# A change to a kernel

A Trainium2 kernel in raw Bass. Each change is traced through the code before it is run; then its result is given, and at the end why.

## The inputs

From the reference program:

~~~python
kernel_name = 'mk_xattn_ffn_d4_seqx_r8_e36f10'
~~~

The reference program's inputs, by name, type and shape:

~~~text
x: float32 [4, 256, 512]
ctx_4096: float32 [4, 64, 512]
L0_xattn_Wq: float32 [1536, 512]
L0_xattn_Wk: float32 [384, 512]
L0_xattn_Wv: float32 [384, 512]
L0_xattn_Wo: float32 [512, 1536]
L0_ffn_w_gate: float32 [1376, 512]
L0_ffn_w_up: float32 [1376, 512]
L0_ffn_w_down: float32 [512, 1376]
L1_ffn_A_w: float32 [512, 512]
L1_ffn_B_w: float32 [512, 512]
L1_ffn_Wq_w: float32 [16, 512]
L1_ffn_keys: float32 [64, 16]
L2_xattn_Wq: float32 [512, 512]
L2_xattn_bq: float32 [512]
L2_xattn_Wk: float32 [512, 512]
L2_xattn_bk: float32 [512]
L2_ffn_gate_w: float32 [513, 3]
L2_ffn_gate_b: float32 [3]
L2_ffn_w1: float32 [3, 512, 512]
L2_ffn_b1: float32 [3, 512]
L2_ffn_w2: float32 [3, 512, 512]
L2_ffn_b2: float32 [3, 512]
L3_xattn_wq: float32 [512, 512]
L3_xattn_wk: float32 [128, 512]
L3_xattn_wv: float32 [128, 512]
L3_xattn_wo: float32 [512, 512]
L3_xattn_ln_w: float32 [512]
L3_ffn_w1: float32 [1376, 512]
L3_ffn_w2: float32 [1376, 512]
L3_ffn_w3: float32 [512, 1376]
~~~

## The kernel

This version passes the check below. Parts that the changes do not touch are left out, as marked.

~~~python
import concourse.bass as bass
from concourse import mybir
from contextlib import ExitStack
import numpy as np
FP32 = mybir.dt.float32
F32R = mybir.dt.float32r
INT32 = mybir.dt.int32
ALU = mybir.AluOpType
ACT = mybir.ActivationFunctionType
AX = mybir.AxisListType
P = 128
B, S, D = 4, 256, 512
CTX = 64
TOK = B * S
TILES = TOK // P
KT = D // P
HALF = TOK // 2
TPH = TILES // 2
BPH = B // 2
TPB = S // P
H0, G0, HD0 = 16, 4, 96
HPG = H0 // G0
# ... lines 23 to 28 left out
MOE = 3
H3, KV3, HD3 = 32, 8, 16
HPC = P // HD3
REP3 = H3 // KV3
PAIRS = HPC // 2
# ... lines 34 to 48 left out
    steps = []
# ... lines 50 to 61 left out
def schedule(only=None):
    steps = []
# ... lines 64 to 68 left out
    for n in range(len(units) + PV_LAG):
# ... lines 70 to 79 left out
        if n < len(units):
            s, j = n // per, n % per
            if s < last_stage:
# ... lines 83 to 85 left out
                if j == late + 1:
                    steps.append(("kc0", s + 1))
            if s >= 1 and j in (3, 4):
                steps += [("o0", s - 1, i) for i in (2 * j - 6, 2 * j - 5)]
            if s < last_stage and j >= 5:
                steps += [("q0", s + 1, h) for h in ((0, 1), (2,), (3,))[j - 5]]
# ... lines 92 to 99 left out
    steps += [("o0", last_stage, i) for i in range(TPH)] + [("stats", 1, 1)]
# ... lines 101 to 103 left out
    steps += [("up0", 0, 0), ("turn", 1, 1), ("up0", 0, 1)]
    steps += [("up0", f, hf) for f in range(1, half_f) for hf in range(2)]
    steps += [("down0", 0, t) for t in range(TILES)]
    steps += [("up0", f, hf) for f in range(half_f, FT) for hf in range(2)]
# ... lines 108 to 130 left out
    steps += [("scores1", 2, 0), ("scores1", 2, 1), ("turn", 4, 1), ("pv1", 2, 0), ("scores1", 2, 2),
              ("pv1", 2, 1), ("stats", 5, 0), ("scores1", 2, 3), ("pv1", 2, 2), ("turn", 5, 0), ("pv1", 2, 3),
              ("stats", 5, 1)]
    if only == 5:
# ... lines 135 to 142 stand in the diff
                steps.append(("hid2", e + 1, t // 2, t % 2))
            steps.append(("out2", e, t))
            if e == MOE - 1 and t == TPH - 1:
                steps.append(("stats", 6, 0))
# ... lines 147 to 149 left out
    steps += [("k3", c) for c in range(KT)] + [("v3", b) for b in range(B)]
    steps += [("q3", 0, 0), ("turn", 6, 1)] + [("q3", c, 0) for c in range(1, KT)] + [("q3", c, 1) for c in range(KT)]
    units = [(b, c) for b in range(B) for c in range(KT)]
    steps.append(("keys3", 0, *units[0]))
    for n in range(len(units) + 2):
        if n < len(units):
            steps.append(("scores3", n, *units[n]))
# ... lines 157 to 160 left out
        if n < len(units):
            steps.append(("values3", n, *units[n]))
        if 1 <= n <= len(units):
            steps.append(("turn3", n - 1, *units[n - 1]))
# ... lines 165 to 173 left out
        return steps
    steps += [("up3", 0, 0), ("turn", 7, 1), ("up3", 0, 1)]
    steps += [("up3", f, hf) for f in range(1, half_f) for hf in range(2)]
    steps += [("down3", 0, t) for t in range(TILES)]
# ... lines 178 to 184 stand in the diff
def with_background(steps, first, last, jobs):
    a = next(i for i, s in enumerate(steps) if s[0] == first)
    z = max(i for i, s in enumerate(steps) if s[0] == last)
    total = sum(WEIGHT.get(s[0], 0) for s in steps[a:z])
    out, at, spent = list(steps[:a]), 0, 0.0
    for s in steps[a:z]:
        spent += WEIGHT.get(s[0], 0)
# ... lines 192 to 196 left out
LAYER_STAGES = {"layer0": ("v0", "k0", "kc0", "q0", "scores0", "turn0", "pv0", "o0", "up0", "down0"),
                "layer1": ("scores1", "turn1", "pv1", "router1", "route1", "z1", "zt1", "b1"),
                "layer2": ("k2", "m2", "c2", "gate2", "strength", "choice", "hid2", "out2", "bq"),
                "layer3": ("k3", "v3", "q3", "scores3", "turn3", "pv3", "o3", "up3", "down3")}
SHARED = {f"{stage}_{kind}": f"{layer}_{kind}" for layer, stages in LAYER_STAGES.items() for stage in stages
          for kind in ("product", "high", "low", "added")}
# ... lines 203 to 206 left out
        self.sems, self.count, self.at = {}, {}, {}
        self.bank, self.bank_of, self.user, self.last_step = 0, {}, {}, {}
# ... lines 209 to 213 left out
    def mark(self, name, key, by=1):
        shared = SHARED.get(name, name)
        self.count[shared] = self.count.get(shared, 0) + by
        self.at[name, key] = self.count[shared]
        return self.sem(name), by
    def when(self, name, key):
        return self.sem(name), self.known.at[name, key] if self.known else 1
# ... lines 221 to 229 left out
def build(nc, a, out, known, only=None):
    ctx = ExitStack()
    with ctx:
        sig = Signals(nc, ctx, known)
# ... lines 234 to 258 left out
        q0 = sb("q0", [HD0, 2, 2, HPG, HALF], F32R, s0)
        k0 = sb("k0", [HD0, 2, 2, BPH, KEYS0], F32R, s0)
        v0 = sb("v0", [P, 2, TPH + BPH, G0 * HD0], F32R, s0)
# ... lines 262 to 302 left out
        one = sb("one", [P, P], FP32, l)
        row0 = sb("row0", [P, P], FP32, l)
# ... lines 305 to 308 left out
        gt = sb("gt", [P, 12, TILES], FP32, l)
        fl = sb("fl", [P, 2, MOE, TILES], FP32, l)
        fb = sb("fb", [P, 2, MOE, TILES], FP32, l)
        cf = sb("cf", [P, MOE, TILES], FP32, l)
        ra = sb("ra", [P, 4, TILES], FP32, l)
        l.close()
        l = ExitStack()
        q3 = sb("q3", [P, 2, KT, TOK], F32R, l)
        kd3 = sb("kd3", [P, 2, 2, HPC, CTX], F32R, l)
        vd3 = sb("vd3", [P, 2, 2, PAIRS, P], F32R, l)
        kr3 = sb("kr3", [P, 2, KT, B * CTX], F32R, l)
        v3 = sb("v3", [CTX, 2, B, KV3 * HD3], F32R, l)
# ... lines 321 to 434 left out
        steps = []
# ... lines 436 to 500 left out
        def _(sp):
            sp.dma_start(x[:, 0:TPH], a["x"][:, 0:TPH]).then_inc(*sig.mark("x_loaded0", 0, 16))
            sp.dma_start(x[:, TPH:], a["x"][:, TPH:]).then_inc(*sig.mark("x_loaded1", 0, 16))
            def load_chunk(i):
# ... lines 505 to 512 left out
                for n, (ix, src) in enumerate(loads):
                    dst = view if ix == (slice(None),) else view[:, ix[0]]
                    sp.dma_start(dst, src).then_inc(*sig.mark(f"weight_staged{i % 2}", i, 16))
            nf_src = (a["L3_w1"], a["L3_w2"])
            def nf_rows(m, f):
# ... lines 518 to 522 left out
                src = nf_src[m][f * P:f * P + w] if m < 2 else a["L3_w3"][:, f * D:f * D + n]
                sp.dma_start(nf_w[0:w, i % 2, 0:n], src).then_inc(*sig.mark(f"nf4_rows{i % 2}", (m, f), 16))
            def nf_turned(m):
                for i, dst in enumerate((nf_max[m], nf_rcp[m])):
                    sp.wait_ge(*sig.when("nf4_turned", (m, i)))
                    sp.dma_start(dst, nf_t[0:88, i]).then_inc(*sig.mark(f"nf4_maxima_stored{i}", m, 16))
            def broadcast_rows(dst_tile, src, m, f):
                w = fwidth(f)
                pairs = []
                if m < 2:
                    for ph in range(2):
                        rows = src[f * 8:f * 8 + 8, 0:w].rearrange("(k two) n -> two k n", two=2)[ph]
                        dst = dst_tile[64 * ph:64 * ph + 64, 0:KT * w].rearrange("p (k n) -> p k n", k=KT)
# ... lines 536 to 548 left out
            def nf_load(n, m, f):
# ... lines 550 to 558 left out
                src = turned_src[m].rearrange("(k p) n -> p k n", p=P)[:, :, f * P:f * P + w] if m < 2 \
                    else a["L3_w3T"][f * P:f * P + w]
                dst = nf_w[0:rows, n % 2, 0:size]
                dst = dst.rearrange("p (k n) -> p k n", k=KT) if m < 2 else dst
                sp.dma_start(dst, src).then_inc(*sig.mark(f"nf4_weights{n % 2}", n, 16))
                for dst, src in broadcast_rows(nf_a[:, n % 2], nf_max[m], m, f) + broadcast_rows(nf_r[:], nf_rcp[m], m, f):
                    sp.dma_start(dst, src).then_inc(*sig.mark(f"nf4_weights{n % 2}", n, 16))
# ... lines 566 to 588 left out
        def _(pool):
# ... lines 590 to 594 left out
            def small_loads(when, pairs):
                for w in when:
                    pool.wait_ge(*sig.when(*w))
                for name, dst, src in pairs:
                    pool.dma_start(dst, src).then_inc(*sig.mark(f"loaded_{name}", 0, 16))
# ... lines 600 to 621 left out
            def hid2(e, c, hf):
                pool.wait_ge(*sig.when("h2_high", (e, c, hf)))
                i = (e * KT + c) * 2 + hf
                cs = slice(hf * HALF, (hf + 1) * HALF)
                g.tensor_tensor(h2[:, e % 2, 1, c, cs], hf2[:, i % 2], h2[:, e % 2, 0, c, cs].bitcast(FP32),
                                ALU.subtract).then_inc(*sig.mark("h2_low", (e, c, hf)))
            def keys3(n, b, c):
# ... lines 629 to 631 left out
                if n >= 2:
                    pool.wait_ge(*sig.when("scores3_product", (n - 2, TPB - 1)))
                for part in range(2):
                    ins = g.tensor_tensor(kd3[:, n % 2, part],
                                          kr3[:, part, c, b * CTX:(b + 1) * CTX].bitcast(FP32).unsqueeze(1).broadcast_to((P, HPC, CTX)),
                                          hm3[:].unsqueeze(2).broadcast_to((P, HPC, CTX)), ALU.mult)
                ins.then_inc(*sig.mark("keys3", n))
            for s in steps:
                kind, args = s[0], s[1:]
                if kind == "split":
                    split(*args)
                elif kind == "keys3":
                    keys3(*args)
                elif kind == "nf":
                    nf(*args)
                elif kind == "hid2":
                    hid2(*args)
                elif kind == "scores1" and args == (1, 0):
# ... lines 650 to 652 left out
                elif kind == "stats" and args == (5, 1):
                    pool.wait_ge(*sig.when("pv1_product", (2, B - 1, 1)))
                    pool.wait_ge(*sig.when("x_done", (5, 1)))
                    small_loads([], [("b1c", b1c[:], a["L2_b1"]),
                                     ("b2b", b2b[:], a["L2_b2"][0:2].partition_broadcast(P)),
                                     ("gwf", gwf[:, :, 0:MOE], a["L2_gw"][0:D].rearrange("(k p) n -> p k n", p=P)),
                                     ("gwr", gwr[:, 0:MOE], a["L2_gw"][D].partition_broadcast(P)),
                                     ("gbr", gbr[:, 0:MOE], a["L2_gb"].partition_broadcast(P))])
                    g.memset(gwf[:, :, MOE:4], 0.0).then_inc(*sig.mark("pool_gate", "pad"))
                    for n, t in (("vis", vis), ("txt", txt), ("one", one), ("row0", row0)):
                        g.memset(t[:], 1.0).then_inc(*sig.mark("pool_gate", n))
                    g.memset(p8[:], -1.0).then_inc(*sig.mark("pool_gate", "p8"))
                    pool.wait_ge(*sig.when("pool_gate", "row0"))
                    for n, t, base_, mult in (("visf", vis, VISION - 1, -1), ("txtf", txt, -VISION, 1), ("row0f", row0, 0, -1)):
                        g.affine_select(out=t[:], in_=t[:], compare_op=ALU.is_ge, fill=0.0, base=base_,
                                        pattern=[[0, P]], channel_multiplier=mult).then_inc(*sig.mark("pool_gate", n))
                elif kind == "out2" and args == (1, 0):
                    small_loads([("out2_added", (0, TILES - 1))], [("b2last", b2b[:, 0], a["L2_b2"][2].partition_broadcast(P))])
                elif kind == "stats" and args == (6, 1):
                    pool.wait_ge(*sig.when("out2_product", (MOE - 1, TILES - 1)))
# ... lines 673 to 676 left out
                    g.affine_select(out=hm3[:], in_=hm3[:], compare_op=ALU.is_ge, fill=0.0, base=0,
                                    pattern=[[-HD3, HPC]], channel_multiplier=1).then_inc(*sig.mark("pool_head", "b"))
                    pool.wait_ge(*sig.when("pool_head", "b"))
                    g.affine_select(out=hm3[:], in_=hm3[:], compare_op=ALU.is_ge, fill=0.0, base=HD3 - 1,
                                    pattern=[[HD3, HPC]], channel_multiplier=-1).then_inc(*sig.mark("head_mask", 0))
                    g.memset(vd3[:].bitcast(FP32), 0.0).then_inc(*sig.mark("vd3_clear", 0))
        @block.scalar
        def _(act):
            sc = nc.scalar
            def high(stage, key, dst, src, product=None, func=ACT.Copy, **kw):
                act.wait_ge(*sig.when(*(product or (f"{stage}_product", key))))
                sc.activation(dst, src, func, **kw).then_inc(*sig.mark(f"{stage}_high", key))
# ... lines 689 to 696 left out
            def turn(layer, hf):
                for c in range(KT):
                    key = (layer, hf, c)
                    dst = xT[:, 0, c, hf * HALF:(hf + 1) * HALF]
# ... lines 701 to 716 left out
            def scores0(n, s, bl, h):
# ... lines 718 to 724 left out
            def turn0(n, s, bl, h):
# ... lines 726 to 732 left out
            def pv0(n, s, bl, h):
                high("pv0", n, q0[:, s % 2, 0, h, bl * S:(bl + 1) * S], psum(("pv0", n))[0:HD0, 0:S])
            def up0(f, hf):
# ... lines 736 to 748 left out
            def down0(part, t):
                if part == 0:
                    act.wait_ge(*sig.when("down0_product", (part, t)))
                    sc.activation(acc0[:, t], psum(("down0", part, t))[:], ACT.Copy).then_inc(*sig.mark("down0_part", t))
# ... lines 753 to 756 left out
            def scores1(layer, b):
                n = (layer, b)
                act.wait_ge(*sig.when("max1", n))
                if b >= 2 or layer == 2:
                    prev = (layer, b - 2) if b >= 2 else (1, B - 2 + b)
                    act.wait_ge(*sig.when("turn1_product", prev))
                for i in range(TPB):
                    src = psum(("scores1", layer, b))[:, i * CTX:(i + 1) * CTX] if layer == 1 else s1[:, b % 2, i]
                    sc.activation(e1[:, b % 2, i], src, ACT.Exp, scale=1.0 if layer == 1 else D ** -0.5,
                                  bias=mx[:, b % 4, 2 + i:3 + i], accum_out=sm[:, b % 4, i:i + 1])\
                        .then_inc(*sig.mark("exp1", (layer, b, i)))
            def pv1(layer, b):
                if b >= 2 or layer == 2:
                    prev = (layer, b - 2, 1) if b >= 2 else (1, B - 2 + b, 1)
# ... lines 771 to 774 left out
            def route1(t):
                act.wait_ge(*sig.when("route1_rep", t))
                for i, src in ((2, r1[:, 0, t]), (3, r1[:, 1, t])):
                    sc.activation(r1[:, i, t], src, ACT.Exp, bias=rs[:, t:t + 1]).then_inc(*sig.mark("route1_exp", (t, i)))
# ... lines 779 to 784 left out
            def k2_(c):
                act.wait_ge(*sig.when("loaded_bk", 0))
                high("k2", c, k2[:, 0, c], psum(("k2", c))[:, 0:B * CTX], func=ACT.Identity, bias=bk[:, c:c + 1])
            def m2_(c):
                high("m2", c, m2[:, 0, c], psum(("m2", c))[:, 0:B * CTX])
            def c2_():
                act.wait_ge(*sig.when("c2_product", 0))
                sc.activation(c2[:], psum(("c2",))[:, 0:B * CTX], ACT.Copy).then_inc(*sig.mark("c2_ready", 0))
            def k2_prep():
                act.wait_ge(*sig.when("bq_wide", 0))
                sc.activation(bqw[:, 0], bqf[:], ACT.Copy).then_inc(*sig.mark("bq_high", 0))
            def gate2(t):
                if t == 0:
# ... lines 798 to 804 stand in the diff
                i = (e * KT + c) * 2 + hf
                act.wait_ge(*sig.when("hid2_product", (e, c, hf)))
                act.wait_ge(*sig.when("loaded_b1c", 0))
                if i >= 2:
# ... lines 809 to 811 left out
                sc.activation(hf2[:, i % 2], psum(("hid2", e, c, hf))[:], func, bias=b1c[:, e, c:c + 1])\
                    .then_inc(*sig.mark("hid2_value", (e, c, hf)))
            def k3_(c):
                high("k3", c, kr3[:, 0, c], psum(("k3", c))[:, 0:B * CTX])
            def v3_(b):
                high("v3", b, v3[:, 0, b], psum(("v3", b))[0:CTX, 0:KV3 * HD3])
            def q3_(c, hf):
                high("q3", (c, hf), q3[:, 0, c, hf * HALF:(hf + 1) * HALF], psum(("q3", c, hf))[:])
            def scores3(n, b, c):
                for i in range(TPB):
                    act.wait_ge(*sig.when("shift3", (n, i)))
                    sc.activation(e3[:, n % 2, i], e3[:, n % 2, i], ACT.Exp, scale=HD3 ** -0.5)\
                        .then_inc(*sig.mark("exp3", (n, i)))
            def turn3(n, b, c):
                for i in range(2):
                    act.wait_ge(*sig.when("turn3_product", (n, i)))
                    if n >= 1:
                        act.wait_ge(*sig.when("pv3_product", n - 1))
                    sc.activation(eT3[:, 0, 2 * i:2 * i + 2], psum(("turn3", n, i))[:].rearrange("p (k n) -> p k n", k=2),
                                  ACT.Copy).then_inc(*sig.mark("turn3_high", (n, i)))
            def pv3(n, b, c):
                high("pv3", n, q3[:, 0, c, b * S:(b + 1) * S], psum(("pv3", n))[:, 0:S])
# ... lines 834 to 842 left out
            def nf_turn(m):
                for i in range(2):
# ... lines 845 to 847 left out
                    elif i == 0:
# ... lines 849 to 851 left out
            handlers = {"split": split, "turn": turn, "v0": v0_, "k0": k0_, "kc0": kc0_, "q0": q0_, "scores0": scores0,
# ... lines 853 to 862 left out
        def _(dve):
            v = nc.vector
            links = [0]
            def link(ins):
                links[0] += 1
                ins.then_inc(sig.sem("vector_chain"), 1)
                dve.wait_ge(sig.sem("vector_chain"), links[0])
            def low(stage, key, dst, src, hi):
                dve.wait_ge(*sig.when(f"{stage}_high", key))
                v.tensor_tensor(dst, src, hi.bitcast(FP32), ALU.subtract).then_inc(*sig.mark(f"{stage}_low", key))
# ... lines 873 to 934 left out
            def scores0(n, s, bl, h):
                for i in range(TPB):
                    dve.wait_ge(*sig.when("scores0_product", (n, i)))
                    ins = v.tensor_reduce(mx[:, n % 4, i:i + 1], psum(("scores0", n, i))[:, 0:KEYS0], AX.X, ALU.max,
                                          negate=True)
# ... lines 940 to 948 left out
            def turn0(n, s, bl, h):
                dve.wait_ge(*sig.when("turn0_high", (n, 0)))
                v.tensor_tensor(eT0[:, n % 2, 1, 0:2], psum(("turn0", n, 0))[:].rearrange("p (k n) -> p k n", k=2),
                                eT0[:, n % 2, 0, 0:2].bitcast(FP32), ALU.subtract).then_inc(*sig.mark("turn0_low", (n, 0)))
                dve.wait_ge(*sig.when("turn0_high", (n, 1)))
                v.tensor_tensor(eT0[0:CTX, n % 2, 1, 2], psum(("turn0", n, 1))[0:CTX, 0:S],
                                eT0[0:CTX, n % 2, 0, 2].bitcast(FP32), ALU.subtract).then_inc(*sig.mark("turn0_low", (n, 1)))
            def pv0(n, s, bl, h):
                cs = slice(bl * S, (bl + 1) * S)
                low("pv0", n, q0[:, s % 2, 1, h, cs], psum(("pv0", n))[0:HD0, 0:S], q0[:, s % 2, 0, h, cs])
            def add_to_x(stage, key, t, src, name=None, mark=None, scale=None):
# ... lines 960 to 962 left out
                if scale is None:
                    v.tensor_tensor(x[:, t], src, x[:, t], ALU.add).then_inc(*sig.mark(*mark))
                else:
                    v.scalar_tensor_tensor(x[:, t], src, scale, x[:, t], ALU.mult, ALU.add).then_inc(*sig.mark(*mark))
            def o0(s, i):
# ... lines 968 to 992 left out
            def up0(f, hf):
# ... lines 994 to 1000 left out
                v.tensor_tensor(f0[0:w, n % 2, 0], psum(("up0", f, hf, 1))[0:w], g0[0:w, n % 2], ALU.mult)\
# ... lines 1002 to 1011 left out
            def down0(part, t):
                if part == 0:
                    return
                dve.wait_ge(*sig.when("down0_product", (part, t)))
# ... lines 1016 to 1028 left out
            def scores1(layer, b):
                dve.wait_ge(*sig.when("scores1_product", (layer, b)))
                src = psum(("scores1", layer, b))[:, 0:TPB * CTX].rearrange("p (i n) -> p i n", i=TPB)
                if layer == 2:
# ... lines 1033 to 1039 left out
                    src = s1[:, b % 2]
# ... lines 1041 to 1074 left out
            def zt1(t):
# ... lines 1076 to 1079 left out
                v.tensor_tensor(zg[:, t % 2].rearrange("p (e r) -> p e r", e=NE),
                                psum(("z1", t))[:].rearrange("p (e r) -> p e r", e=NE),
                                r1[:, 1, t].unsqueeze(2).broadcast_to((P, NE, RANK)), ALU.mult)\
# ... lines 1083 to 1088 left out
            def k2_(c):
                dve.wait_ge(*sig.when("k2_high", c))
                v.scalar_tensor_tensor(k2[:, 1, c], psum(("k2", c))[:, 0:B * CTX], bk[:, c:c + 1],
                                       k2[:, 0, c].bitcast(FP32), ALU.add, ALU.subtract).then_inc(*sig.mark("k2_low", c))
            def m2_(c):
                low("m2", c, m2[:, 1, c], psum(("m2", c))[:, 0:B * CTX], m2[:, 0, c])
# ... lines 1095 to 1101 left out
                v.tensor_tensor(bqw[:, 1], bqf[:], bqw[:, 0].bitcast(FP32), ALU.subtract).then_inc(*sig.mark("bq_low", 0))
            def gate2(t):
                if t == 0:
                    dve.wait_ge(*sig.when("gw_high", 0))
# ... lines 1106 to 1117 stand in the diff
                link(v.reciprocal(ra[:, 2, 0:B], ra[:, 1, 0:B]))
                ratio = ra[:, 3, :].rearrange("p (b i) -> p b i", i=TPB)
                for i in range(TPB):
                    ins = v.tensor_tensor(ratio[:, :, i], ra[:, 0, 0:B], ra[:, 2, 0:B], ALU.mult)
                link(ins)
                dve.wait_ge(*sig.when("loaded_gwr", 0))
                dve.wait_ge(*sig.when("loaded_gbr", 0))
                for e in range(MOE):
                    link(v.scalar_tensor_tensor(lg[:, :, e], ra[:, 3], gwr[:, e:e + 1], lg[:, :, e], ALU.mult, ALU.add))
                    link(v.tensor_scalar(lg[:, :, e], lg[:, :, e], gbr[:, e:e + 1], None, ALU.add))
# ... lines 1128 to 1133 stand in the diff
                dve.wait_ge(*sig.when("pool_gate", "p8"))
                link(v.tensor_tensor(p8[:, :, 0:MOE], lg[:, :, 0:MOE], gt[:, 2].unsqueeze(2).broadcast_to((P, TILES, MOE)),
                                     ALU.mult))
                for t in range(TILES):
                    ins = v.max(t8[:, t], p8[:, t])
                link(ins)
                link(v.tensor_tensor(gt[:, 3], t8[:, :, 0], t8[:, :, 1], ALU.add))
                link(v.tensor_scalar(gt[:, 3], gt[:, 3], 1e-8, None, ALU.add))
# ... lines 1142 to 1147 stand in the diff
                link(v.tensor_tensor(gt[:, 9], B_, C_, ALU.is_ge))
                link(v.tensor_scalar(gt[:, 10], gt[:, 7], -1.0, 1.0, ALU.mult, ALU.add))
                link(v.tensor_scalar(gt[:, 11], gt[:, 9], -1.0, 1.0, ALU.mult, ALU.add))
                link(v.tensor_scalar(gt[:, 4], gt[:, 8], -1.0, 1.0, ALU.mult, ALU.add))
                for i, e, p_, q_ in ((0, 0, 7, 8), (0, 1, 10, 9), (0, 2, 4, 11), (1, 2, 8, 9), (1, 1, 7, 11), (1, 0, 10, 4)):
# ... lines 1153 to 1158 stand in the diff
                for i in range(TPB):
                    ins = v.tensor_copy(fbv[:, :, :, i], src[:, :, :, 0])
                link(ins)
                for e in range(MOE):
# ... lines 1163 to 1168 stand in the diff
                if e >= 2:
                    dve.wait_ge(*sig.when("out2_product", (e - 2, TILES - 1)))
                v.tensor_copy(h2[:, e % 2, 0, c, hf * HALF:(hf + 1) * HALF], hf2[:, i % 2])\
                    .then_inc(*sig.mark("h2_high", (e, c, hf)))
            def out2(e, t):
                dve.wait_ge(*sig.when("out2_product", (e, t)))
                dve.wait_ge(*sig.when("loaded_b2last" if e == MOE - 1 else "loaded_b2b", 0))
                if (e, t) != (0, 0):
                    dve.wait_ge(*sig.when("out2_added", (e, t - 1) if t else (e - 1, TILES - 1)))
                link(v.tensor_tensor(y2[:], psum(("out2", e, t))[:], b2b[:, e % 2], ALU.add))
                v.scalar_tensor_tensor(x[:, t], y2[:], cf[:, e, t:t + 1], x[:, t], ALU.mult, ALU.add)\
                    .then_inc(*sig.mark("out2_added", (e, t)))
                if e == MOE - 1 and t % TPH == TPH - 1:
                    done(6, t // TPH, "out2_added", (e, t))
            def k3_(c):
                low("k3", c, kr3[:, 1, c], psum(("k3", c))[:, 0:B * CTX], kr3[:, 0, c])
            def v3_(b):
                low("v3", b, v3[:, 1, b], psum(("v3", b))[0:CTX, 0:KV3 * HD3], v3[:, 0, b])
            def q3_(c, hf):
                cs = slice(hf * HALF, (hf + 1) * HALF)
                low("q3", (c, hf), q3[:, 1, c, cs], psum(("q3", c, hf))[:], q3[:, 0, c, cs])
            def values3(n, b, c):
                if n >= 2:
# ... lines 1192 to 1205 stand in the diff
                    dve.wait_ge(*sig.when("scores3_product", (n, i)))
                    src = psum(("scores3", n, i))[:].rearrange("p (h k) -> p h k", h=HPC)
                    link(v.tensor_reduce(mx[:, n % 4, i * HPC:(i + 1) * HPC], src, AX.X, ALU.max))
                    if n >= 2:
                        dve.wait_ge(*sig.when("turn3_product", (n - 2, 1)))
                    v.tensor_tensor(e3[:, n % 2, i].rearrange("p (h k) -> p h k", h=HPC), src,
                                    mx[:, n % 4, i * HPC:(i + 1) * HPC].unsqueeze(2).broadcast_to((P, HPC, CTX)),
                                    ALU.subtract).then_inc(*sig.mark("shift3", (n, i)))
            def scale3(n):
                for i in range(TPB):
                    dve.wait_ge(*sig.when("exp3", (n, i)))
                    e = e3[:, n % 2, i].rearrange("p (h k) -> p h k", h=HPC)
                    hs = slice(i * HPC, (i + 1) * HPC)
                    link(v.tensor_reduce(sm[:, n % 4, hs], e, AX.X, ALU.add))
                    link(v.reciprocal(mx[:, n % 4, hs], sm[:, n % 4, hs]))
                    v.tensor_tensor(e, e, mx[:, n % 4, hs].unsqueeze(2).broadcast_to((P, HPC, CTX)), ALU.mult)\
                        .then_inc(*sig.mark("probs3", (n, i)))
            def turn3(n, b, c):
                for i in range(2):
                    dve.wait_ge(*sig.when("turn3_high", (n, i)))
                    v.tensor_tensor(eT3[:, 1, 2 * i:2 * i + 2], psum(("turn3", n, i))[:].rearrange("p (k n) -> p k n", k=2),
                                    eT3[:, 0, 2 * i:2 * i + 2].bitcast(FP32), ALU.subtract)\
                        .then_inc(*sig.mark("turn3_low", (n, i)))
            def pv3(n, b, c):
                cs = slice(b * S, (b + 1) * S)
                low("pv3", n, q3[:, 1, c, cs], psum(("pv3", n))[:, 0:S], q3[:, 0, c, cs])
# ... lines 1232 to 1235 left out
            def up3(f, hf):
                w, n = fwidth(f), 2 * f + hf
                cs = slice(hf * HALF, (hf + 1) * HALF)
# ... lines 1239 to 1249 left out
            def down3(part, t):
                if part:
                    dve.wait_ge(*sig.when("down3_added", (0, t)))
                add_to_x("down3", (part, t), t, psum(("down3", part, t))[:])
# ... lines 1254 to 1270 left out
            def nf(n, m, f, j):
# ... lines 1272 to 1278 left out
                part = nf_y[0:rows, part_no(n, j), 0:size]
                if j >= 4:
                    dve.wait_ge(*sig.when("nf4_added", (n, j - 2)))
                elif n and j == 3:
                    dve.wait_ge(*sig.when("nf4_dequantised", n - 1))
                elif n:
                    dve.wait_ge(*sig.when("nf4_added", (n - 1, len(BOUNDS) - 2 + j)))
                if j == 1:
                    link(v.tensor_scalar(part, w_, float(BOUNDS[0]), CODE_STEPS[0], ALU.is_gt, ALU.mult))
                    v.tensor_scalar(part, part, float(CODE[0]), None, ALU.add).then_inc(*sig.mark("nf4_step", (n, 1)))
                else:
                    v.tensor_scalar(part, w_, float(BOUNDS[j - 1]), CODE_STEPS[j - 1], ALU.is_gt, ALU.mult)\
                        .then_inc(*sig.mark("nf4_step", (n, j)))
            handlers = {"stats": stats, "turn": turn, "v0": v0_, "k0": k0_, "kc0": kc0_, "q0": q0_, "scores0": scores0,
                        "turn0": turn0, "scale0": scale0, "scale3": scale3, "pv0": pv0, "o0": o0, "up0": up0, "down0": down0, "scores1": scores1,
                        "pv1": pv1, "router1": router1, "route1": route1, "z1": z1, "zt1": zt1, "b1": b1, "k2": k2_,
                        "m2": m2_, "c2": c2_, "gate2": gate2, "moe": moe, "hid2": hid2, "out2": out2, "k3": k3_,
                        "v3": v3_, "q3": q3_, "values3": values3, "scores3": scores3, "turn3": turn3,
                        "pv3": pv3, "o3": o3, "up3": up3,
                        "down3": down3, "nf_max": nf_max_, "nf": nf}
            for s in steps:
                if s[0] == "k2" and s[1] == 0:
                    dve.wait_ge(*sig.when("pv1_product", (1, B - 1, 1)))
                    v.memset(bqf[:], 1.0).then_inc(*sig.mark("ones_ready", 0))
                if s[0] in handlers:
                    handlers[s[0]](*s[1:])
        @block.tensor
        def _(pe):
            mm = nc.tensor.matmul
            here = [0]
            def claim(key, *freed_by):
                n, ended = sig.next_bank(key, *freed_by)
                for event in ended:
                    pe.wait_ge(*sig.when(*event))
                return banks[n]
# ... lines 1314 to 1319 left out
            def product(dst, pairs):
                passes = []
                for l_, r_ in pairs:
                    if len(r_) == 1:
                        passes += [(l_[1], r_[0]), (l_[0], r_[0])]
                    elif len(l_) == 1:
# ... lines 1326 to 1328 left out
                for i, (l_, r_) in enumerate(passes):
                    ins = mm(dst, l_, r_, start=i == 0, stop=i == len(passes) - 1)
# ... lines 1331 to 1335 left out
            ALL = slice(None)
# ... lines 1337 to 1339 left out
            def turn(layer, hf):
                layer_of[hf] = layer
                pe.wait_ge(*sig.when("ident_ready", 0))
                for c in range(KT):
                    key = (layer, hf, c)
                    bank = claim(("turn", *key), ("turn_low", key))
# ... lines 1346 to 1361 left out
            def qk(s, user, c0, c1, moving, dst):
                w = [need(("qk0", s, i), user) for i in range(2)]
                pairs = [([w[k // 2][q][:, k % 2, c0:c1] for q in range(2)], moving(k)) for k in range(KT)]
                product(dst, pairs).then_inc(*sig.mark(*user))
# ... lines 1366 to 1380 left out
            def scores0(n, s, bl, h):
# ... lines 1382 to 1389 left out
            def turn0(n, s, bl, h):
# ... lines 1391 to 1398 left out
            def pv0(n, s, bl, h):
# ... lines 1400 to 1408 left out
            def o0(s, i):
# ... lines 1410 to 1469 left out
            def router1():
                pe.wait_ge(*sig.when("loaded_wq1", 0))
                pe.wait_ge(*sig.when("loaded_keyT", 0))
                bank = claim(("router1",), ("router1_low", 0))
                for k in range(KT):
                    ins = mm(bank[:, k * NE:(k + 1) * NE], wq1[:, k * P:(k + 1) * P], keyT[:], start=True, stop=True)
                ins.then_inc(*sig.mark("router1_product", 0))
            def route1(t):
                pe.wait_ge(*sig.when("router1_low", 0))
                xt_ready(t // TPH)
                bank = claim(("route1", t), ("route1_rep", t))
                pairs = [(xt(k, t * P, (t + 1) * P), [rw[:, q, k] for q in range(2)]) for k in range(KT)]
                product(bank[:, 0:NE], pairs).then_inc(*sig.mark("route1_product", t))
            def z1(t):
# ... lines 1484 to 1486 left out
                bank = claim(("z1", t), ("gated1", t))
                pairs = [(xt(k, t * P, (t + 1) * P), [w[k // 2][q][:, k % 2] for q in range(2)]) for k in range(KT)]
                product(bank[:], pairs).then_inc(*sig.mark(*user))
            def zt1(t):
                pe.wait_ge(*sig.when("gated1", t))
                bank = claim(("zt1", t), ("zt1_low", t))
# ... lines 1493 to 1495 left out
            def b1(t):
# ... lines 1497 to 1499 left out
                bank = claim(("b1", t), ("b1_added", t))
                pairs = [([zT[:, t % 2, q, k] for q in range(2)], [w[k // 2][q][:, k % 2] for q in range(2)]) for k in range(KT)]
                product(bank[:], pairs).then_inc(*sig.mark(*user))
            def ctx_product(stage, c, moving, freed_by):
# ... lines 1504 to 1507 left out
                bank = claim((stage, c), freed_by)
                pairs = [([w[k // 2][q][:, k % 2, c * P:(c + 1) * P] for q in range(2)], [moving[:, q, k] for q in range(2)])
                         for k in range(KT)]
                product(bank[:, 0:B * CTX], pairs).then_inc(*sig.mark(*user))
            def c2_():
                pe.wait_ge(*sig.when("bq_low", 0))
                bank = claim(("c2",), ("c2_ready", 0))
                pairs = [([bqw[:, q, k] for q in range(2)], [k2[:, q, k] for q in range(2)]) for k in range(KT)]
                product(bank[:, 0:B * CTX], pairs).then_inc(*sig.mark("c2_product", 0))
            def gate2(t):
                pe.wait_ge(*sig.when("gw_low", 0))
                xt_ready(t // TPH)
# ... lines 1520 to 1526 stand in the diff
                even = ab[:].rearrange("p (b i) -> p i b", i=TPB)
# ... lines 1528 to 1540 stand in the diff
                xt_ready(hf)
                bank = claim(("hid2", e, c, hf), ("hid2_value", (e, c, hf)))
                pairs = [([w[k // 2][q][:, k % 2, c * P:(c + 1) * P] for q in range(2)], xt(k, hf * HALF, (hf + 1) * HALF))
                         for k in range(KT)]
                product(bank[:], pairs).then_inc(*sig.mark(*user))
            def out2(e, t):
                user = ("out2_product", (e, t))
                w = [need(("out2", e, i), user) for i in range(2)]
                pe.wait_ge(*sig.when("h2_low", (e, KT - 1, t // TPH)))
                bank = claim(("out2", e, t), ("out2_added", (e, t)))
# ... lines 1551 to 1553 left out
            def v3_(b):
                user = ("v3_product", b)
                w = need(("v3", 0), user)
                bank = claim(("v3", b), ("v3_low", b))
# ... lines 1558 to 1560 left out
                product(bank[0:CTX, 0:KV3 * HD3], pairs).then_inc(*sig.mark(*user))
            def q3_(c, hf):
                user = ("q3_product", (c, hf))
                w = [need(("q3", i), user) for i in range(2)]
                xt_ready(hf)
                bank = claim(("q3", c, hf), ("q3_low", (c, hf)))
# ... lines 1567 to 1569 left out
            def scores3(n, b, c):
                pe.wait_ge(*sig.when("q3_low", (c, b // BPH)))
                pe.wait_ge(*sig.when("keys3", n))
                for i in range(TPB):
                    t = TPB * b + i
                    bank = claim(("scores3", n, i), ("shift3", (n, i)))
                    product(bank[:], [([q3[:, q, c, t * P:(t + 1) * P] for q in range(2)],
                                       [kd3[:, n % 2, q].rearrange("p h k -> p (h k)") for q in range(2)])])\
                        .then_inc(*sig.mark("scores3_product", (n, i)))
            def turn3(n, b, c):
                for j in range(2):
                    bank = claim(("turn3", n, j), ("turn3_low", (n, j)))
# ... lines 1582 to 1587 left out
            def pv3(n, b, c):
                pe.wait_ge(*sig.when("turn3_low", (n, 1)))
                pe.wait_ge(*sig.when("values3", n))
                bank = claim(("pv3", n), ("pv3_low", n))
                pairs = [([vd3[:, n % 2, q, p] for q in range(2)], [eT3[:, q, p] for q in range(2)]) for p in range(PAIRS)]
                product(bank[:, 0:S], pairs).then_inc(*sig.mark("pv3_product", n))
            def o3(t):
# ... lines 1595 to 1597 left out
                bank = claim(("o3", t), ("o3_added", t))
                pairs = [([q3[:, q, k, t * P:(t + 1) * P] for q in range(2)], [w[k // 2][q][:, k % 2] for q in range(2)])
                         for k in range(KT)]
                product(bank[:], pairs).then_inc(*sig.mark(*user))
            def down3(part, t):
                user = ("down3_product", (part, t))
                lo, hi = (0, half_f) if part == 0 else (half_f, FT)
                pe.wait_ge(*sig.when("h3_low", 2 * hi - 1))
                bank = claim(("down3", part, t), ("down3_added", (part, t)))
# ... lines 1607 to 1609 left out
            def nf_turn(m):
                pe.wait_ge(*sig.when("nf4_rcp", m))
                bank = claim(("nf_turn", m), ("nf4_turned", (m, 1)))
# ... lines 1613 to 1615 left out
            handlers = {"turn": turn, "v0": v0_, "k0": k0_, "kc0": kc0_, "q0": q0_, "scores0": scores0, "turn0": turn0,
                        "pv0": pv0, "o0": o0, "down0": down0, "scores1": scores1, "pv1": pv1, "router1": router1,
                        "route1": route1, "z1": z1, "zt1": zt1, "b1": b1, "c2": c2_, "gate2": gate2, "moe": moe,
                        "hid2": hid2, "out2": out2, "v3": v3_, "q3": q3_, "scores3": scores3, "turn3": turn3,
                        "pv3": pv3, "o3": o3, "down3": down3, "nf_turn": nf_turn,
                        "up0": lambda f, hf: up("up0", f, hf, (("silu0", 2 * f + hf), ("inter0", 2 * f + hf))),
# ... lines 1622 to 1626 left out
                pe.wait_ge(*sig.when("weight_low", chunk_no["ctxT"]))
            base_at = -1
            for s in steps:
                if s[0] in ("load", "split"):
# ... lines 1631 to 1641 stand in the diff
            layer = {None: 8}.get(only, only)
            for hf in range(2):
                if layer == 8:
                    sp.wait_ge(*sig.when("down3_added", (1, (hf + 1) * TPH - 1)))
# ... lines 1646 to 1650 left out
def lay_out(i):
# ... lines 1652 to 1654 left out
    rows = [((c * HPC + h) // REP3) * HD3 + j for c in range(KT) for h in range(HPC) for j in range(HD3)]
    return {
        "x": d["x"].reshape(TILES, P, D),
        "ctx": d["ctx_4096"],
        "ctxT": t(d["ctx_4096"].reshape(B * CTX, D).T),
# ... lines 1660 to 1670 left out
        "L2_b1": t(d["L2_ffn_b1"].reshape(MOE, KT, P).transpose(2, 0, 1)), "L2_b2": d["L2_ffn_b2"],
# ... lines 1672 to 1677 left out
def write_program(nc, shapes, known, only=None):
    aps = {n: nc.dram_tensor(f"in_{n}", shape, FP32, kind="ExternalInput").ap() for n, shape in shapes.items()}
    aps["x"] = aps["x"].rearrange("t p d -> p t d")
    out = nc.dram_tensor("out_x", (TILES, P, D), FP32, kind="ExternalOutput").ap()
# ... lines 1682 to 1693 left out
~~~

## The check

Each version is built for the chip and then run in the instruction-level simulator with its race detector on. The run must end, and the outputs must be finite and agree with the reference within bounds. A version can fail by a data race, a semaphore race, a deadlock, NaN or inf, wrong values, a read of memory that it has not written, or a refusal by the build. The simulator fills memory that was never written with NaN and refuses most reads of bytes that still belong to an earlier tile.

## Change 1, to the kernel above

~~~diff
--- before.py
+++ after.py
@@ -135,8 +135,9 @@
         return steps
     steps += [("gate2", t) for t in range(TPH)]
     steps += [("hid2", 0, 0, 0), ("turn", 5, 1), ("hid2", 0, 0, 1)]
-    steps += [("gate2", t) for t in range(TPH, TILES)] + [("moe",)]
-    steps += [("hid2", 0, c, hf) for c in range(1, KT) for hf in range(2)]
+    steps += [("gate2", t) for t in range(TPH, TILES)]
+    for i in range(2 * (KT - 1)):
+        steps += [("moe", i)] * (i < 4) + [("hid2", 0, 1 + i // 2, i % 2)]
     for e in range(MOE):
         for t in range(TILES):
             if e + 1 < MOE:
@@ -178,7 +179,7 @@
     steps += [("up3", f, hf) for f in range(half_f, FT) for hf in range(2)]
     steps += [("down3", 1, t) for t in range(TILES)]
     return steps
-WEIGHT = {"v0": 1.9, "k0": 2.6, "kc0": .7, "q0": 2.6, "scores0": .9, "turn0": .4, "pv0": 1, "o0": 2.6, "up0": 5.2,
+WEIGHT = {"v0": 1.9, "k0": 2.6, "kc0": .7, "q0": 2.6, "scores0": .9, "turn0": .4, "pv0": 1, "o0": 2.6, "up0": 3,
           "down0": 4.8, "scores1": 2, "pv1": 1.6, "route1": 1, "z1": 2.6, "zt1": .5, "b1": 2.6, "k2": 1.3, "m2": 1.3,
           "gate2": 1.2, "hid2": 2.6, "out2": 2.6, "k3": 1.3, "v3": 1, "q3": 2.6, "scores3": 1.3, "turn3": .5,
           "pv3": 1.3, "o3": 2.6, "up3": 5.2, "down3": 4}
@@ -798,7 +799,9 @@
                     act.wait_ge(*sig.when("pool_gate", "pad"))
                     act.wait_ge(*sig.when("loaded_gwf", 0))
                     sc.activation(gw[:, 0], gwf[:], ACT.Copy).then_inc(*sig.mark("gw_high", 0))
-            def moe():
+            def moe(part):
+                if part != 1:
+                    return
                 act.wait_ge(*sig.when("moe_shift", 0))
                 sc.activation(lg[:, :, 0:MOE], lg[:, :, 0:MOE], ACT.Exp).then_inc(*sig.mark("moe_exp", 0))
             def hid2(e, c, hf):
@@ -1106,12 +1109,11 @@
                     v.tensor_tensor(gw[:, 1], gwf[:], gw[:, 0].bitcast(FP32), ALU.subtract).then_inc(*sig.mark("gw_low", 0))
                 dve.wait_ge(*sig.when("gate2_product", t))
                 v.tensor_copy(lg[:, t, 0:MOE], psum(("gate2", t))[:, 0:MOE]).then_inc(*sig.mark("logits2", t))
-            def moe():
+            def moe0():
                 dve.wait_ge(*sig.when("strength_product", 0))
                 pb = psum(("strength",))
                 dve.wait_ge(*sig.when("logits2", TILES - 1))
-                link(v.tensor_copy(ra[:, 0, 0:3 * B], pb[:, 0:3 * B]) if False else
-                     v.tensor_copy(gt[:, 0:3, 0:B], pb[:, 0:3 * B].rearrange("p (a b) -> p a b", a=3)))
+                link(v.tensor_copy(gt[:, 0:3, 0:B], pb[:, 0:3 * B].rearrange("p (a b) -> p a b", a=3)))
                 link(v.tensor_tensor(ra[:, 0, 0:B], gt[:, 1, 0:B], gt[:, 2, 0:B], ALU.add))
                 link(v.tensor_scalar(ra[:, 0, 0:B], ra[:, 0, 0:B], 1.0 / ((S - VISION) * D), None, ALU.mult))
                 link(v.tensor_scalar(ra[:, 1, 0:B], gt[:, 0, 0:B], 1.0 / (VISION * D), 1e-8, ALU.mult, ALU.add))
@@ -1128,6 +1130,7 @@
                 link(v.tensor_reduce(gt[:, 0], lg[:, :, 0:MOE], AX.X, ALU.max))
                 v.tensor_tensor(lg[:, :, 0:MOE], lg[:, :, 0:MOE], gt[:, 0].unsqueeze(2).broadcast_to((P, TILES, MOE)),
                                 ALU.subtract).then_inc(*sig.mark("moe_shift", 0))
+            def moe1():
                 dve.wait_ge(*sig.when("moe_exp", 0))
                 link(v.tensor_reduce(gt[:, 1], lg[:, :, 0:MOE], AX.X, ALU.add))
                 link(v.reciprocal(gt[:, 2], gt[:, 1]))
@@ -1142,6 +1145,7 @@
                 link(v.reciprocal(gt[:, 4], gt[:, 3]))
                 link(v.tensor_tensor(gt[:, 5], t8[:, :, 0], gt[:, 4], ALU.mult))
                 link(v.tensor_tensor(gt[:, 6], t8[:, :, 1], gt[:, 4], ALU.mult))
+            def moe2():
                 A_, B_, C_ = (p8[:, :, e] for e in range(MOE))
                 link(v.tensor_tensor(gt[:, 7], A_, B_, ALU.is_ge))
                 link(v.tensor_tensor(gt[:, 8], A_, C_, ALU.is_ge))
@@ -1153,6 +1157,7 @@
                     link(v.tensor_tensor(fl[:, i, e], gt[:, p_], gt[:, q_], ALU.mult))
                 link(v.tensor_tensor(fl[:, 1], fl[:, 0], fl[:, 1], ALU.add))
                 v.tensor_scalar(fl[:, 1], fl[:, 1], -1.0, 1.0, ALU.mult, ALU.add).then_inc(*sig.mark("choice2", 0))
+            def moe3():
                 dve.wait_ge(*sig.when("choice_product", 0))
                 src = psum(("choice",))[:, 0:2 * MOE * TILES].rearrange("p (a b i) -> p a b i", a=2 * MOE, i=TPB)
                 fbv = fb[:].rearrange("p c e t -> p (c e) t").rearrange("p a (b i) -> p a b i", i=TPB)
@@ -1163,6 +1168,8 @@
                     link(v.tensor_tensor(cf[:, e], fb[:, 0, e], gt[:, 5], ALU.mult))
                     link(v.tensor_tensor(gt[:, 3], fb[:, 1, e], gt[:, 6], ALU.mult))
                     link(v.tensor_tensor(cf[:, e], cf[:, e], gt[:, 3], ALU.add))
+            def moe(part):
+                (moe0, moe1, moe2, moe3)[part]()
             def hid2(e, c, hf):
                 i = (e * KT + c) * 2 + hf
                 dve.wait_ge(*sig.when("hid2_value", (e, c, hf)))
@@ -1192,14 +1199,14 @@
                     dve.wait_ge(*sig.when("pv3_product", n - 2))
                 dve.wait_ge(*sig.when("vd3_clear", 0))
                 dve.wait_ge(*sig.when("v3_low", b))
+                groups = HPC // REP3
                 for part in range(2):
-                    for p in range(PAIRS):
-                        kv = (c * HPC + 2 * p) // REP3
-                        for j in range(2):
-                            r = slice(CTX * j, CTX * (j + 1))
-                            col = (2 * p + j) * HD3
-                            ins = v.tensor_copy(vd3[r, n % 2, part, p, col:col + HD3],
-                                                v3[:, part, b, kv * HD3:(kv + 1) * HD3].bitcast(FP32))
+                    src = v3[:, part, b, c * groups * HD3:(c + 1) * groups * HD3].bitcast(FP32)\
+                        .rearrange("p (u d) -> p u d", d=HD3).unsqueeze(2).broadcast_to((CTX, groups, PAIRS // groups, HD3))
+                    for j in range(2):
+                        blocks = vd3[CTX * j:CTX * (j + 1), n % 2, part].rearrange("p q (a d) -> p (q a) d", d=HD3)
+                        dst = blocks[:, j::HPC + 2].rearrange("p (u w) d -> p u w d", u=groups)
+                        ins = v.tensor_copy(dst, src)
                 ins.then_inc(*sig.mark("values3", n))
             def scores3(n, b, c):
                 for i in range(TPB):
@@ -1520,7 +1527,14 @@
                 bank = claim(("gate2", t), ("logits2", t))
                 pairs = [(xt(k, t * P, (t + 1) * P), [gw[:, q, k] for q in range(2)]) for k in range(KT)]
                 product(bank[:, 0:4], pairs).then_inc(*sig.mark("gate2_product", t))
-            def moe():
+            def moe(part):
+                if part == 3:
+                    pe.wait_ge(*sig.when("choice2", 0))
+                    bank = claim(("choice",), ("out2_added", (0, 0)))
+                    mm(bank[:, 0:2 * MOE * TILES], row0[:], fl[:].rearrange("p c e t -> p (c e t)"), start=True, stop=True)\
+                        .then_inc(*sig.mark("choice_product", 0))
+                if part:
+                    return
                 pe.wait_ge(*sig.when("strength", 1))
                 pe.wait_ge(*sig.when("pool_gate", "row0f"))
                 bank = claim(("strength",), ("moe_shift", 0))
@@ -1528,13 +1542,6 @@
                 for i, (mask, src) in enumerate(((vis, even[:, 0]), (txt, even[:, 0]), (one, even[:, 1]))):
                     ins = mm(bank[:, i * B:(i + 1) * B], mask[:], src, start=True, stop=True)
                 ins.then_inc(*sig.mark("strength_product", 0))
-                choice_pending.append(1)
-            choice_pending = []
-            def choice():
-                pe.wait_ge(*sig.when("choice2", 0))
-                bank = claim(("choice",), ("out2_added", (0, 0)))
-                mm(bank[:, 0:2 * MOE * TILES], row0[:], fl[:].rearrange("p c e t -> p (c e t)"), start=True, stop=True)\
-                    .then_inc(*sig.mark("choice_product", 0))
             def hid2(e, c, hf):
                 user = ("hid2_product", (e, c, hf))
                 w = [need(("hid2", e, i), user) for i in range(2)]
@@ -1631,11 +1638,7 @@
                     continue
                 base_at += 1
                 here[0] = base_at
-                if choice_pending and s[0] in ("hid2", "out2"):
-                    choice_pending.pop()
-                    handlers[s[0]](*s[1:])
-                    choice()
-                elif s[0] in handlers:
+                if s[0] in handlers:
                     handlers[s[0]](*s[1:])
         @block.sync
         def _(sp):
~~~

### Trace

1. The hunks in order.
- Schedule: `("moe",)` becomes `("moe", i)`, i = 0..3, between `hid2` steps.
- `WEIGHT["up0"]` goes from 5.2 to 3, which moves background jobs.
- ScalarE `moe(part)` acts only for part 1; touches `lg`, `moe_shift`, `moe_exp`.
- VectorE `moe` splits into `moe0`..`moe3` with a dispatcher; a dead `if False` branch goes. Touches `gt`, `ra`, `lg`, `p8`, `fl`, `fb`, `cf`.
- VectorE `values3`: 16 copies into `vd3` become 4 strided copies from `v3`.
- TensorE `moe(part)`: part 0 issues `strength`, part 3 issues `choice`; `choice_pending` and `choice()` go, in the handlers and in the dispatch loop.

2. The new order. KT = 4, so i runs 0..5: moe0, hid2(0,1,0), moe1, hid2(0,1,1), moe2, hid2(0,2,0), moe3, hid2(0,2,1), hid2(0,3,0), hid2(0,3,1). `[("moe", i)] * False` is empty for i = 4, 5. The six `hid2` steps are the old six in the old order. All three handlers take `part`. The printed GpSimd loop has no `moe` branch.

3. Does the order close a cycle? One event at a time:
- `strength_product`: TensorE, moe 0; VectorE waits in moe0.
- `moe_shift`: VectorE, moe0; ScalarE waits at moe 1, a later step.
- `moe_exp`: ScalarE, moe 1; VectorE waits in moe1. Before it ScalarE runs hid2(0,1,0), needing `hid2_product` from TensorE at that step and, for i >= 2, a left-out wait (lines 809 to 811).
- `choice2`: VectorE, moe2; TensorE waits at moe 3. VectorE must first pass hid2(0,1,0) and (0,1,1), whose products TensorE issues before moe 3.
- `choice_product`: TensorE, moe 3; VectorE waits in moe3.
Each wait points at the same or an earlier step. The old order had VectorE waiting on a later TensorE step; that edge is gone.

4. Bank release. `claim(("choice",), ("out2_added", (0, 0)))` holds its bank until out2(0,0) is added. `next_bank` is left out. With rotation over 8 banks, the old claims after `choice` were five hid2(0,..), hid2(1,0,0) and out2(0,0), seven in all. The new ones are three hid2(0,..), hid2(1,0,0) and out2(0,0), five in all. The bank comes round later than out2(0,0), with more margin than before. The `strength` bank is freed by `moe_shift` in moe0, the same step as its claim. A later claim of it waits on an earlier event.

5. Who protects the `choice` bank read? `v.tensor_copy(fbv[:, :, :, i], src[:, :, :, 0])` follows `dve.wait_ge(*sig.when("choice_product", 0))` and ends in `link(ins)`. The release `out2_added` (0,0) comes later on VectorE, after that link. TensorE cannot rewrite the bank early.

6. Same-engine neighbours on VectorE. The Trainium skill, "VectorE: DVE Perf Modes", states that a read-after-write between consecutive VectorE instructions is not safe without a semaphore.
- moe0 ends with a write of `lg` marked `moe_shift`. The next instruction, the `hid2` copy, touches `h2` and `hf2`. moe1 reads `lg` after the `moe_exp` wait, which follows `moe_shift`.
- moe1 ends in `link` on `gt[:, 6]`; the `p8` write was linked too, so moe2 reads settled data.
- moe2 ends with `fl[:, 1]` marked `choice2`; only TensorE reads it, after its wait.
- moe3 writes `gt[:, 3]`, last read by the linked reciprocal in moe1. It ends in a link on `cf`, ahead of `out2`.
No printed `hid2` line writes `gt`, `lg`, `p8` or `t8`.

7. Counter values. `moe_shift`, `moe_exp`, `choice2`, `choice_product` and `strength_product` match no `SHARED` name, since `choice` and `strength` as stages give `choice_product` and `strength_product`. Correction: both stages are listed under `layer2`, so both marks map to `layer2_product`, shared with `gate2_product` and `hid2_product`. All those increments come from TensorE matmuls. The Trainium skill, "TensorE: Matmul & The Clock Gate", states that matmuls start and end in program order. `mark` records the count at issue, so the moved `choice` mark gets its new value and each value has one meaning.

8. `values3` indices. HPC = 8, REP3 = 4, PAIRS = 4, groups = 2.
- Source: columns c·32 to (c+1)·32; c = 0 gives 0:32, c = 3 gives 96:128, within KV3·HD3 = 128. The shape is (64, 2, 16), then (64, 2, 2, 16) after the broadcast.
- `blocks`: `vd3[rows, slot, part]` is (64, 4, 128). q steps 128 and a steps 16 over 8, so they merge to (64, 32, 16).
- `j::10` for j = 0 gives 0, 10, 20, 30; for j = 1 it gives 1, 11, 21, 31. Four blocks each, the last inside 32.
- The old destination was pair p, column (2p+j)·16, i.e. block 8p + 2p + j = 10p + j. These match.
- The old kv was (8c + 2p)//4 = 2c + p//2. The new split has p = 2u + w and source group 2c + u. For c = 2, p = 3 both give 5.
The bytes and values are the same.

9. Legality of these copies. Both operands are SBUF on VectorE, with three free dims. Steps are 320, 160, 1 for the destination and 16, 0, 1 for the source, all within one row. The Trainium skill, "SBUF — State Buffer", says partitions come from dim 0 alone, and these do. The copy has one input, so the rule on two inputs in different quadrants does not apply. The dtypes stay FP32 in, F32R out. Whether the builder accepts a stepped slice followed by `rearrange` is not printed.

10. Ordering of the copies. The waits on `pv3_product` n − 2, `vd3_clear` and `v3_low` remain. The four copies write disjoint regions (part × j), and `values3` is marked on the last. `pv3` waits on that mark. The off-diagonal zeros still come from the GpSimd memset.

11. The weight. `with_background` spreads jobs in proportion to weight between `first` and `last`. A smaller `up0` weight shifts jobs toward the other steps, in unchanged job order. The placement lines (192 to 196), the callers and `need` are left out, so a load or `nf` job landing against its consumer or a reused buffer cannot be traced. The printed `nf` waits are keyed by job number, not by position. The `moe` steps have weight 0; the three extra steps raise `base_at` for later steps.

12. Weighing. No printed line shows a race, cycle or wrong index. The riskiest new access is the strided write into `vd3`. It is closed by the index match 10p + j and by `dve.wait_ge(*sig.when("pv3_product", n - 2))`. The moved `choice` matmul is closed by its `choice2` wait. What remains open lies in unseen lines: background placement, which could deadlock or race, and acceptance of the stepped slice. The forecast is a pass.

Verdict before the run: it passes the check (chance of passing: 80 in 100).

### Result

The version passed the check.

## Why change 1 passed

A near version failed with a data race:

~~~text
RaceCondition: Serialization hazard (Pool instruction with Q7 core 4 writing SBUF partitions 64-79 then Pool instruction with Q7 core 0 writing SBUF partitions 64-79): the earlier instruction is Pool instruction #638 and engine Pool is only synchronized with Pool instructions through #633 when the current instruction issues; two Q7 cores both reading, or both writing, the same 16 SBUF partitions at the same time can corrupt data and hang the Pool engine (seen on trn2 hardware). Make the Pool engine wait for the earlier instruction's completion before it issues the current one.
Earlier instruction:
[cut]
~~~

From that version to this one (the hunks that bear on the fault; one other is left out):

~~~diff
--- before.py
+++ after.py
@@ -638,25 +638,8 @@
                                           hm3[:].unsqueeze(2).broadcast_to((P, HPC, CTX)), ALU.mult)
                 ins.then_inc(*sig.mark("keys3", n))
-            def values3(n, b, c):
-                if n >= 2:
-                    pool.wait_ge(*sig.when("pv3_product", n - 2))
-                if n < 2:
-                    pool.wait_ge(*sig.when("vd3_clear", 0))
-                pool.wait_ge(*sig.when("v3_low", b))
-                for part in range(2):
-                    for p in range(PAIRS):
-                        kv = (c * HPC + 2 * p) // REP3
-                        for j in range(2):
-                            r = slice(CTX * j, CTX * (j + 1))
-                            col = (2 * p + j) * HD3
-                            ins = g.tensor_copy(vd3[r, n % 2, part, p, col:col + HD3],
-                                                v3[:, part, b, kv * HD3:(kv + 1) * HD3].bitcast(FP32))
-                ins.then_inc(*sig.mark("values3", n))
             for s in steps:
                 kind, args = s[0], s[1:]
                 if kind == "split":
                     split(*args)
-                elif kind == "values3":
-                    values3(*args)
                 elif kind == "keys3":
                     keys3(*args)
@@ -1212,4 +1195,18 @@
                 cs = slice(hf * HALF, (hf + 1) * HALF)
                 low("q3", (c, hf), q3[:, 1, c, cs], psum(("q3", c, hf))[:], q3[:, 0, c, cs])
+            def values3(n, b, c):
+                if n >= 2:
+                    dve.wait_ge(*sig.when("pv3_product", n - 2))
+                dve.wait_ge(*sig.when("vd3_clear", 0))
+                dve.wait_ge(*sig.when("v3_low", b))
+                groups = HPC // REP3
+                for part in range(2):
+                    src = v3[:, part, b, c * groups * HD3:(c + 1) * groups * HD3].bitcast(FP32)\
+                        .rearrange("p (u d) -> p u d", d=HD3).unsqueeze(2).broadcast_to((CTX, groups, PAIRS // groups, HD3))
+                    for j in range(2):
+                        blocks = vd3[CTX * j:CTX * (j + 1), n % 2, part].rearrange("p q (a d) -> p (q a) d", d=HD3)
+                        dst = blocks[:, j::HPC + 2].rearrange("p (u w) d -> p u w d", u=groups)
+                        ins = v.tensor_copy(dst, src)
+                ins.then_inc(*sig.mark("values3", n))
             def scores3(n, b, c):
                 for i in range(TPB):
~~~

The place most open to breaking was `values3`. It writes `vd3[CTX * j:CTX * (j + 1), n % 2, part]` from `v3`, which sits on partitions 0 to 63, so for j = 1 the destination is partitions 64 to 127.

The near version ran these copies as `g.tensor_copy` on GpSimd. The message states the rule: two Q7 cores both writing the same 16 partitions at once can corrupt data, and Pool was synchronized only through #633 when the earlier writer was #638.

Cores count from the operand's start partition. A j = 1 copy writes partitions 64-79 from core 0, while a Pool instruction starting at partition 0 writes them from core 4. Both instructions are cut from the message; the j = 1 copy is the only printed Pool write that starts at partition 64. The earlier writer is likely a `kd3` write in `keys3`, since the `vd3` memset was covered by the `vd3_clear` wait; the Pool `split` and `nf` bodies are not printed. The Trainium skill, "GPSIMD Engine Reference", agrees that consecutive Pool instructions are no barrier between cores.

Here `v.tensor_copy(dst, src)` runs on VectorE, as it did before the change, so no such Pool pair arises. Its ordering comes from the waits on `pv3_product` n − 2, `vd3_clear` and `v3_low`. The stride `j::HPC + 2` gives blocks 10p + j, the old destinations. The pass is a simulator result; a run on the chip is not run.

The trace in hindsight. Steps 3 and 8 decided it: no wait points forward, and the strided blocks equal 10p + j with kv = 2c + u.

Step 7 opens falsely, `choice_product` and `strength_product` "match no `SHARED` name"; both map to `layer2_product`, as the step itself corrects.

Step 4 rested on the left-out `next_bank` and an assumed rotation over 8 banks; its counts, seven and five, follow from the printed loop but leave out any bank claimed by a background job. Step 9 left the stepped slice to the builder, and step 11 rested on left-out placement lines. The result settles all three for this check: the build accepted the slice, and no deadlock or race arose. The trace did not note that the partition-64 copies depend on staying off GpSimd.

To carry over. When many small copies are merged into one strided copy, recompute destination block and source group against the old indices and confirm the waits survive. When such copies move to GpSimd with a destination starting at a partition other than 0, check that Pool waits for the completion of earlier Pool writes to those same partitions.
